# A change to a kernel

A Trainium2 kernel in Tile for eight cores. Each change is traced through the code before it is run; then its result is given, and at the end why.

## The inputs

From the reference program:

~~~python
kernel_name = 'mk_decoder_postln_d1_seqx_r8_d3d1ed'
~~~

The reference program's inputs, by name, type and shape, before any split over the cores:

~~~text
x: bfloat16 [64, 64, 256]
ctx_2048: bfloat16 [64, 64, 256]
L0_attn_qkv_w: bfloat16 [768, 256]
L0_attn_qkv_b: bfloat16 [768]
L0_attn_out_w: bfloat16 [256, 256]
L0_attn_out_b: bfloat16 [256]
L0_attn_alibi_slopes: bfloat16 [16]
L0_xattn_Wh: bfloat16 [2, 128, 128]
L0_xattn_wg_w: bfloat16 [256, 256]
L0_xattn_wo_w: bfloat16 [256, 256]
L0_xattn_gn_gamma: bfloat16 [256]
L0_xattn_gn_beta: bfloat16 [256]
L0_ffn_gate_w: bfloat16 [64, 256]
L0_ffn_experts_w1: bfloat16 [64, 176, 256]
L0_ffn_experts_w2: bfloat16 [64, 256, 176]
L0_ffn_shared_gate_up: bfloat16 [704, 256]
L0_ffn_shared_down: bfloat16 [256, 352]
~~~

## The kernel

This version passes the check below. Parts that the changes do not touch are left out, as marked.

~~~python
import contextlib
import functools
import math
import ml_dtypes
import numpy as np
import concourse.bass as bass
import concourse.tile as tile
from concourse import mybir
from concourse.libnrt import ArmIdentity, get_dma_mask_from_physical
AXES = ("core_a", "core_b", "hbm")
BF = mybir.dt.bfloat16
F32 = mybir.dt.float32
ALU = mybir.AluOpType
ACT = mybir.ActivationFunctionType
AX = mybir.AxisListType
NEG = -1.0e9
def input_shard_spec():
    return {
        "x": (AXES, None, None),
        "ctx_2048": (AXES, None, None),
        "L0_ffn_experts_w1": (AXES, None, None),
        "L0_ffn_experts_w2": (AXES, None, None),
    }
def _tables():
# ... lines 25 to 33 left out
    on = np.zeros((128, 2, 32))
# ... lines 35 to 38 left out
    row = np.arange(128)[:, None, None, None, None, None]
    jj, c, b2, bp, kk = np.ix_(np.arange(4), np.arange(2), np.arange(2), np.arange(2), np.arange(64))
# ... lines 41 to 45 left out
    t2["later"] = np.tile(np.where((p[:, None] >= 64) & (idx_[None, :] < p[:, None] - 64), 1.0, 0.0), (1, 2))
    t2["wq"] = np.where((p[:, None] - 32) // 8 == 0, 1.0, np.tile(-idx_[None, :], (128, 2)))
# ... lines 48 to 56 left out
    D = np.where(expo[None] <= 0, gam[:, None, None] ** expo[None], 0.0)
    D = D / np.sqrt(D.sum(-1))[:, None, :] / math.sqrt(128.0)
# ... lines 59 to 68 left out
        res.append((np.concatenate(parts, axis=1).astype(dt), offs))
    return res
def kernel(tc, ins, outs):
    nc = tc.nc
    out = outs[0]
    GROUPS = [list(range(8))]
    tabs = _tables()
    dram = [nc.inline_tensor(tb, name="tbl%d" % i) for i, (tb, _) in enumerate(tabs)]
    with contextlib.ExitStack() as outer:
# ... lines 78 to 87 left out
        def ps(dt=F32):
            return pp.tile([128, 512 if dt == F32 else 1024], dt, name="ps", tag="b%d" % next(taken))
        def pw(dt=F32):
            return [ps(dt), ps(dt)]
        nc.scalar.preload_act_table_set("natural_log_exp_and_others")
        wall = cp.tile([128, 8, 5888], BF, name="wall")
        sall = cp.tile([128, 8, 64], F32, name="sall")
        x_sb = ep.tile([128, 4, 256], BF, name="x_sb", tag="g7")
        nc.sync.dma_start(out=x_sb[:], in_=ins["x"][:, :, :].rearrange("b (s t) d -> (b s) t d", t=4))
        Ts = [(cp if i in (0, 2, 3) else ep).tile([128, tb.shape[1]], BF if i < 3 else F32, name="T%d" % i) for i, (tb, _) in enumerate(tabs)]
        TO = {n: (i, a, b) for i, (_, o) in enumerate(tabs) for n, (a, b) in o.items()}
        def tb_(n):
            i, a, b = TO[n]
            return Ts[i][:, a:b]
        nc.scalar.dma_start(out=Ts[0][:], in_=dram[0][:, :])
        wqkv = ep.tile([128, 6, 256], BF, name="wqkv", tag="g12")
# ... lines 104 to 106 left out
        slop = ep.tile([128, 8], BF, name="slop")
        for r_ in range(2):
            nc.scalar.dma_start(out=slop[64 * r_:64 * r_ + 64], in_=ins["L0_attn_alibi_slopes"][r_::2].rearrange("(o n) -> o n", o=1).broadcast_to([64, 8]))
        rows = ep.tile([6, 128], BF, name="rows")
        nc.scalar.dma_start(out=rows[:], in_=ins["L0_attn_qkv_b"][:].rearrange("(m p) -> m p", p=128))
        nc.sync.dma_start(out=Ts[3][:], in_=dram[3][:, :])
        sl24 = ep.tile([56, 2], BF, name="sl24")
        nc.scalar.dma_start(out=sl24[32:56, :], in_=ins["L0_attn_alibi_slopes"][:].rearrange("(g n r) -> g n r", g=1, r=2).broadcast_to([3, 8, 2]))
        nc.sync.dma_start(out=Ts[1][:], in_=dram[1][:, :])
        RmX = ep.tile([128, 2, 128], BF, name="RmX")
# ... lines 117 to 119 left out
        orow = ep.tile([1, 256], BF, name="orow")
        nc.sync.dma_start(out=orow[:], in_=ins["L0_attn_out_b"][:].rearrange("(o n) -> o n", o=1))
        outw = ep.tile([128, 2, 256], BF, name="outw")
        nc.sync.dma_start(out=outw[:], in_=ins["L0_attn_out_w"][:, :].rearrange("(c p) h -> p c h", p=128))
        bvr = ep.tile([1, 256], BF, name="bvr")
        nc.scalar.dma_start(out=bvr[:], in_=ins["L0_attn_qkv_b"][512:768].rearrange("(o n) -> o n", o=1))
        gate = ep.tile([64, 256], BF, name="gate")
        nc.sync.dma_start(out=gate[:], in_=ins["L0_ffn_gate_w"][:, :])
        ctx_sb = ep.tile([128, 4, 256], BF, name="ctx_sb")
        nc.sync.dma_start(out=ctx_sb[:], in_=ins["ctx_2048"][:, :, :].rearrange("(t b) s d -> (b s) t d", b=2))
        wh = ep.tile([128, 2, 128], BF, name="wh")
        nc.sync.dma_start(out=wh[:], in_=ins["L0_xattn_Wh"][:, :, :].rearrange("h d e -> d h e"))
        w1a = ep.tile([128, 8, 256], BF, name="w1a", tag="g4")
        w1b = ep.tile([96, 4, 256], BF, name="w1b")
        w1d = ins["L0_ffn_experts_w1"]
        nc.sync.dma_start(out=w1a[:], in_=w1d[:, 0:128, :].rearrange("a i h -> i a h"))
        for e2 in range(2):
            nc.sync.dma_start(out=w1b[48 * e2:48 * e2 + 48], in_=w1d[e2::2, 128:176, :].rearrange("a i h -> i a h"))
        w2n = cp.tile([128, 2, 8, 176], BF, name="w2n", tag="g6")
        for c in range(2):
            nc.sync.dma_start(out=w2n[:, c, :, :], in_=ins["L0_ffn_experts_w2"][:, c * 128:(c + 1) * 128, :].rearrange("a p i -> p a i"))
        wg = ep.tile([128, 2, 256], BF, name="wg")
        nc.sync.dma_start(out=wg[:], in_=ins["L0_xattn_wg_w"][:, :].rearrange("(c p) h -> p c h", p=128))
        wo = ep.tile([128, 2, 256], BF, name="wo")
        nc.sync.dma_start(out=wo[:], in_=ins["L0_xattn_wo_w"][:, :].rearrange("(c p) h -> p c h", p=128))
        gnb = ep.tile([128, 2, 256], BF, name="gnb")
        nc.sync.dma_start(out=gnb[:, 0, :], in_=ins["L0_xattn_gn_gamma"][:].rearrange("(o n) -> o n", o=1).broadcast_to([128, 256]))
        nc.sync.dma_start(out=gnb[:, 1, :], in_=ins["L0_xattn_gn_beta"][:].rearrange("(o n) -> o n", o=1).broadcast_to([128, 256]))
        sgu = cp.tile([128, 2, 3, 256], BF, name="sgu")
# ... lines 149 to 152 left out
        sdn = cp.tile([128, 2, 352], BF, name="sdn")
# ... lines 154 to 156 left out
        ones = cp.tile([1, 128], BF, name="ones")
        nc.vector.memset(ones[:], 1.0)
        onec = cp.tile([128, 1], BF, name="onec")
        nc.vector.memset(onec[:], 1.0)
        vP = ep.tile([128, 4, 8, 64], BF, name="vP", tag="g5")
        nc.gpsimd.memset(vP[:], 0.0)
        eps = cp.tile([128, 2], F32, name="eps")
        nc.gpsimd.memset(eps[:, 0:1], 1e-5)
        nc.gpsimd.memset(eps[:, 1:2], 1e-3)
        mhalf = cp.tile([128, 1], F32, name="mhalf")
        nc.gpsimd.memset(mhalf[:], -0.5)
        ev = [0]
        latest = {}
        def evac(out_ap, in_ap, eng=None):
            ev[0] += 1
            e = eng or ("v" if ev[0] % 2 else "s")
            latest[e] = nc.vector.tensor_copy(out_ap, in_ap) if e == "v" else nc.scalar.copy(out_ap, in_ap)
        def trans(dst, s):
            np_ = s.shape[0]
            nc.tensor.transpose(dst, s, ident[0:np_, 0:np_])
        order = contextlib.ExitStack()
        order.enter_context(tc.manual_schedule(engines={mybir.EngineType.PE}))
        warm = ep.tile([128, 512], BF, name="warm", tag="g2")
        nc.vector.memset(warm[:], 0.0)
        wt = pw()
        for _ in range(5):
            nc.tensor.matmul(wt[0][:], lhsT=warm[:, 0:128], rhs=warm[:], start=True, stop=True)
        def keep_clock(dst, n, src):
            for _ in range(n):
                nc.tensor.matmul(dst, lhsT=ident, rhs=src, start=True, stop=True, skip_group_check=True)
        xT = ep.tile([128, 2, 512], BF, name="xT", tag="g8")
# ... lines 188 to 192 left out
        wqT = ep.tile([128, 2, 6, 128], BF, name="wqT", tag="g14")
        def qkv_t(mp):
            t = ps(BF)
            tv = t[:, 0:512].rearrange("p (c m n) -> p c m n", c=2, m=2)
            for m2 in range(2):
                for c in range(2):
                    trans(tv[:, c, m2], wqkv[:, mp * 2 + m2, c * 128:(c + 1) * 128])
            evac(wqT[:, :, mp * 2:mp * 2 + 2, :], tv, "vss"[mp])
# ... lines 201 to 204 left out
        bcol = ep.tile([128, 6], F32, name="bcol")
        nc.vector.tensor_copy(bcol[:], tb[:, 0:6])
        qbs = ep.tile([128, 2, 2], F32, name="qbs")
# ... lines 208 to 210 left out
        qE = ep.tile([128, 2, 8, 2, 64], BF, name="qE", tag="g3")
        kT = ep.tile([128, 2, 512], BF, name="kT", tag="g11")
# ... lines 213 to 231 left out
        wmine = cp.tile([128, 5888], BF, name="wmine", tag="g0")
# ... lines 233 to 235 left out
        def weights1(g, e_, one):
            m2 = slice(2 * g, 2 * g + 2)
            for hc in range(2):
                t = one(BF)
                for a in range(4):
                    trans(t[:, a * 128:(a + 1) * 128], w1a[:, 4 * g + a, hc * 128:(hc + 1) * 128])
                for m in range(2):
                    trans(t[:, 512 + m * 96:608 + m * 96], w1b[:, 2 * g + m, hc * 128:(hc + 1) * 128])
                yield
                evac(wm1[:, hc, m2, 0:256], t[:, 0:512].rearrange("p (m n) -> p m n", m=2), e_[hc])
                evac(wm1[:, hc, m2, 256:352], t[:, 512:704].rearrange("p (m n) -> p m n", m=2), e_[hc])
                yield
        def send_w(sem, *cols, after=None):
            for lo, hi in cols:
                cc.remote_dma_broadcast_einops(wall[:, :, lo:hi], wmine[:, lo:hi], remote_sem=cc.sems[sem], repeat="R p f -> S p R f")
                if after is not None:
                    tc.add_manual_dep(cc.last_trigger.ins, after.ins.name, mybir.DependencyInfo(mybir.DependencyClass.Sync, mybir.DependencyReason.DATA), reason="rank loads first")
            cc.wait_inc(cc.sems[sem], 16 * len(cols), acquire=[wall[:, :, lo:hi] for lo, hi in cols])
        def weights2(g, eng, one):
            t = one(BF)
            for a in range(4):
                for c in range(2):
                    trans(t[:, (a * 2 + c) * 128:(a * 2 + c + 1) * 128], w2n[:, c, 4 * g + a, 0:128])
            yield
            for m in range(2):
                evac(wm2[:, 2 * g + m, 0:512], t[:, m * 512:(m + 1) * 512], eng)
            yield
        def weights3(g, eng, one):
            t = one(BF)
            for m in range(2):
                for c in range(2):
                    for e2 in range(2):
                        nc.tensor.transpose(t[64 * e2:64 * e2 + 48, m * 256 + c * 128:m * 256 + (c + 1) * 128], w2n[:, c, 4 * g + 2 * m + e2, 128:176],
                                            ident, tile_position=(0, 64 * e2))
            yield
            for e2 in range(2):
                P = slice(64 * e2, 64 * e2 + 48)
                evac(wm2[P, 2 * g:2 * g + 2, 512:768], t[P, 0:512].rearrange("p (m n) -> p m n", m=2), eng)
            yield
        biasS = ep.tile([128, 4, 2, 64], BF, name="biasS")
        tmpS = ep.tile([128, 4, 2, 64], F32, name="tmpS", tag="g13")
# ... lines 277 to 281 left out
        P = slice(32, 56)
        v32 = ep.tile([56, 2, 64], F32, name="v32")
        lo32 = ep.tile([56, 2, 64], F32, name="lo32")
        hi = ep.tile([56, 2, 64], BF, name="hi")
# ... lines 286 to 293 left out
        mneg = ep.tile([128, 2, 4, 2, 4], BF, name="mneg")
# ... lines 295 to 309 left out
        PT = ep.tile([128, 4, 2, 2, 2, 2, 64], BF, name="PT", tag="g2")
        selm = tb_("selm").rearrange("p (j c b n) -> p j c b n", j=4, c=2, b=2)
        def scores_t(hf):
            tt_ = [ps() for jj in range(4)]
            for c in range(2):
                for b2 in range(2):
                    for bp in range(2):
                        b = hf * 4 + b2 * 2 + bp
                        for jj in range(4):
                            rp = slice(32 * jj, 32 * jj + 32)
                            o = tt_[jj][64 * bp:64 * bp + 64, (c * 2 + b2) * 128:(c * 2 + b2 + 1) * 128]
                            nc.tensor.matmul(o, lhsT=kT[rp, c, b * 64:(b + 1) * 64], rhs=qE[rp, c, b].rearrange("p r q -> p (r q)"),
                                             start=c == 0 and b2 == 0, stop=False, skip_group_check=True, tile_position=(32 * jj, 64 * bp))
            return tt_
        def row_max(hf):
            mt = ps(BF)
            nc.tensor.transpose(mt[0:32, 0:128], mneg[:, hf].rearrange("p j c b -> p (j c b)"), ident)
            with tc.high_priority():
                evac(RmX[0:32, hf, :], mt[0:32, 0:128], "sv"[hf])
        def soft(hf, tt_, jjs=range(4)):
            for jj in jjs:
                for c in range(2):
                    for b2 in range(2):
                        nc.tensor.matmul(tt_[jj][:, (c * 2 + b2) * 128:(c * 2 + b2 + 1) * 128], lhsT=selm[:, jj, c, b2, :], rhs=RmX[:, hf, :], start=False, stop=True, skip_group_check=True)
                nc.scalar.activation(PT[:, jj, hf].rearrange("p c b r q -> p (c b r q)"), tt_[jj][:], ACT.Exp)
        y = cp.tile([128, 4, 256], BF, name="y")
# ... lines 336 to 356 left out
        oT = ep.tile([128, 2, 8, 64], BF, name="oT", tag="g10")
        onesP = tb_("onesP").rearrange("p (r n) -> p r n", r=2)
        def pv_half(hf, banks_):
            db = [bk[:, 0:256] for bk in banks_]
            ob = [bk[:, 256:512] for bk in banks_]
            for par_ in range(2):
                for jj in range(4):
                    for bp in range(2):
                        P = slice(64 * bp, 64 * bp + 64)
# ... lines 366 to 369 left out
            for c in range(2):
                for b2 in range(2):
                    for par_ in range(2):
                        for jj in range(4):
                            for bp in range(2):
                                P = slice(64 * bp, 64 * bp + 64)
# ... lines 376 to 379 left out
            for bp in range(2):
                rc = wp.tile([128, 256], F32, name="rc", bufs=4)
# ... lines 382 to 399 left out
        owT = ep.tile([128, 2, 256], BF, name="owT")
        gT = cp.tile([128, 2, 64], BF, name="gT")
# ... lines 402 to 405 left out
        for hc in range(2):
            trans(t[:, 512 + hc * 64:576 + hc * 64], gate[:, hc * 128:(hc + 1) * 128])
        whT = ep.tile([128, 2, 128], BF, name="whT")
# ... lines 409 to 414 left out
        cT = ep.tile([128, 2, 512], BF, name="cT", tag="g12")
        def ctx_t(c):
            t = ps(BF)
            for tt in range(4):
                trans(t[:, tt * 128:(tt + 1) * 128], ctx_sb[:, tt, c * 128:(c + 1) * 128])
            evac(cT[:, c], t[:, 0:512], "v")
# ... lines 421 to 423 left out
        whh = ep.tile([128, 2, 128], BF, name="whh")
# ... lines 425 to 437 left out
        def half_stats(pieces, e, nm):
            n = len(pieces)
            mv = wp.tile([128, n, 2], F32, name="mv" + nm)
            for i in range(n):
                st = wp.tile([128, 6], F32, name="st")
                nc.vector.bn_stats(st[:], pieces[i])
                latest["mv"] = nc.vector.bn_aggr(mv[:, i, :], st[:])
            r = wp.tile([128, n], F32, name="rstd" + nm)
            nc.scalar.activation(r[:], mv[:, :, 1], ACT.Ln, bias=eps[:, e:e + 1])
            nc.scalar.activation(r[:], r[:], ACT.Exp, scale=-0.5)
            return mv, r
        def normalize(dst, srcs, mv, r, engs, nm):
            if "s" in engs:
                m = wp.tile([128, 2], F32, name="nmr" + nm)
                nc.vector.scalar_tensor_tensor(m[:], mv[:, :, 0], -1.0, r[:], ALU.mult, ALU.mult)
            for i in range(2):
                if engs[i] == "v":
                    nc.vector.tensor_scalar(dst[i], srcs[i], mv[:, i, 0:1], r[:, i:i + 1], ALU.subtract, ALU.mult)
                else:
                    latest["n"] = nc.scalar.activation(dst[i], srcs[i], ACT.Identity, bias=m[:, i:i + 1], scale=r[:, i:i + 1])
        for t in range(4):
            for c in range(2):
                nc.tensor.matmul(zs[t], lhsT=oTf[:, c, t::4], rhs=owT[:, c], start=False, stop=c == 1, skip_group_check=True)
        K2 = ep.tile([128, 2, 512], BF, name="K2", tag="g3")
        t_k2 = pw()
        for h in range(2):
            nc.tensor.matmul(t_k2[h][:], lhsT=whh[:, h], rhs=cT[:, h], start=True, stop=True)
        with tc.high_priority():
            evac(K2[:, 0], t_k2[0][:], "s")
        w2, w3 = weights2(0, "s", ps), weights3(0, "s", ps)
        next(w2)
        next(w3)
        keep_clock(t_k2[0][:], 3, cT[:, 0])
        x1b = ep.tile([128, 4, 256], BF, name="x1b")
        with tc.high_priority():
            sts = [half_stats(zs[2 * g:2 * g + 2], 0, "1") for g in range(2)]
            for g in range(2):
                normalize([x1b[:, 2 * g + i, :] for i in range(2)], zs[2 * g:2 * g + 2], *sts[g], "vs", "1")
        with tc.issue_after(latest["n"].ins):
            evac(K2[:, 1], t_k2[1][:], "s")
            next(w2)
            next(w3)
        x1T = ep.tile([128, 2, 4, 2, 64], BF, name="x1T", tag="g9")
# ... lines 481 to 484 left out
        for c in range(2):
# ... lines 486 to 488 left out
            for bh in range(2):
                with tc.high_priority():
                    evac(x1T[:, c, :, bh, :].rearrange("p b (s t) -> p t b s", t=4), tv[:, :, bh], "vs"[c])
        smine = ep.tile([128, 64], F32, name="smine")
        sp = ps()
        for b in range(8):
            for h in range(2):
                nc.tensor.matmul(sp[64 * h:64 * h + 64, 0:64], lhsT=K2[:, h, b * 64:(b + 1) * 64], rhs=x1T[:, h, b % 4, b // 4, :],
                                 start=b == 0, stop=b == 7, skip_group_check=True, tile_position=(0, 64 * h))
        nc.vector.tensor_tensor(smine[:], sp[:, 0:64], tb_("dnT"), ALU.mult)
        cc.remote_dma_broadcast_einops(sall[:], smine[:], remote_sem=cc.sems[4], repeat="R p f -> S p R f")
        sall_sent = cc.last_trigger.ins
# ... lines 501 to 503 left out
        Wga = ep.tile([128, 4, 256], BF, name="Wga", tag="g5")
        Wgm = ep.tile([128, 4, 256], BF, name="Wgm", tag="g3")
        Wbt = ep.tile([128, 4, 256], BF, name="Wbt", tag="g14")
        for half in range(2):
            t = ps()
            for t2 in range(2):
                tt = half * 2 + t2
                for c in range(2):
                    nc.tensor.matmul(t[:, t2 * 256:(t2 + 1) * 256], lhsT=x1T[:, c, tt].rearrange("p h s -> p (h s)"), rhs=wg[:, c, :], start=t2 == 0 and c == 0, stop=c == 1, skip_group_check=True)
            nc.scalar.activation(Wga[:, half * 2:half * 2 + 2].rearrange("p t n -> p (t n)"), t[:], ACT.Relu)
        V = ep.tile([128, 2, 512], BF, name="V", tag="g13")
        t = pw()
        for b in range(8):
            for h in range(2):
                nc.tensor.matmul(t[b // 4][64 * h:64 * h + 64, (b % 4) * 128:(b % 4 + 1) * 128], lhsT=cT[:, h, b * 64:(b + 1) * 64], rhs=wh[:, h, :],
                                 start=b % 4 == 0, stop=True, skip_group_check=True, tile_position=(0, 64 * h))
        for bh in range(2):
            evac(V[:, bh], t[bh][:], "vs"[bh])
        with tc.issue_after(w_sent):
            nc.gpsimd.tensor_tensor(Wbt[:], Wga[:], gnb[:, 1, :].unsqueeze(1).to_broadcast([128, 4, 256]), ALU.mult)
        for _ in weights1(1, "ss", ps):
            pass
# ... lines 526 to 529 left out
        early_ps.close()
        pa = outer.enter_context(tc.psum_pool(name="pa", bufs=1, reuse_waits="tile"))
        pr = outer.enter_context(tc.psum_pool(name="pr", bufs=4, reuse_waits="tile"))
        mid = contextlib.ExitStack()
        pc = mid.enter_context(tc.psum_pool(name="pc", bufs=1, reuse_waits="tile"))
        banks, turn = [pr] * 4, [0]
        def rot(dt=F32):
            turn[0] += 1
            pool = banks[turn[0] % len(banks)]
            return pool.tile([128, 512 if dt == F32 else 1024], dt, name="rot", tag="rot")
        w3 = weights3(1, "v", lambda dt: pa.tile([128, 1024], dt, name="w3", tag="acc1"))
        next(w3)
        ssum = ep.tile([128, 64], F32, name="ssum")
# ... lines 543 to 545 left out
        AT = ep.tile([128, 64], BF, name="AT")
        sneg = ep.tile([128, 64], F32, name="sneg")
        nc.vector.tensor_scalar(sneg[:], ssum[:], -1.0, 1.0, ALU.mult, ALU.max)
        at = nc.vector.tensor_tensor(AT[:], ssum[:], sneg[:], ALU.max)
        hp.__exit__(None, None, None)
        ob = pc.tile([128, 2, 2, 2, 128], F32, name="ob")
        for g in range(2):
            for bh in range(2):
                for h in range(2):
                    P = slice(64 * h, 64 * h + 64)
                    nc.tensor.matmul(ob[64 * bh:64 * bh + 64, h, g], lhsT=AT[P, :], rhs=V[P, bh, g * 256:(g + 1) * 256], start=g == 0, stop=True, skip_group_check=True, tile_position=(64 * h, 64 * bh))
        sguT = cp.tile([128, 2, 2, 352], BF, name="sguT")
        sdT = cp.tile([128, 3, 256], BF, name="sdT")
        tsg = []
        def shared_w1(*hcs):
            for hc in hcs:
                t = rot(BF)
                for g in range(2):
                    for k in range(3):
                        n = 128 if k < 2 else 96
                        trans(t[:, g * 352 + k * 128:g * 352 + k * 128 + n], sgu[0:n, g, k, hc * 128:(hc + 1) * 128])
                tsg.append(t)
        def shared_w2():
            t = rot(BF)
            tv = t[:, 0:768].rearrange("p (k h) -> p k h", k=3)
            for k in range(3):
                n = 128 if k < 2 else 96
                for c in range(2):
                    trans(tv[0:n, k, c * 128:(c + 1) * 128], sdn[:, c, k * 128:k * 128 + n])
            nc.scalar.copy(sdT[:, 0:2], tv[:, 0:2])
            nc.scalar.copy(sdT[0:96, 2], tv[0:96, 2])
        G = ep.tile([128, 4, 256], BF, name="G", tag="g11")
        dg = ep.tile([128, 4, 128], BF, name="dg", tag="Rm")
        with tc.high_priority():
            with tc.issue_after(at.ins):
                for half in range(2):
                    nc.vector.tensor_tensor(Wgm[:, half * 2:half * 2 + 2], Wga[:, half * 2:half * 2 + 2], gnb[:, 0, :].unsqueeze(1).to_broadcast([128, 2, 256]), ALU.mult)
            mv, r = half_stats([ob[:, :, t // 2, t % 2] for t in range(4)], 1, "g")
            for t in range(4):
              with tc.issue_after(latest["mv"].ins):
                latest["G"] = nc.vector.scalar_tensor_tensor(G[:, t].rearrange("p (h e) -> p h e", h=2), ob[:, :, t // 2, t % 2], mv[:, t, 0:1], Wgm[:, t].rearrange("p (h e) -> p h e", h=2), ALU.subtract, ALU.mult)
                nc.scalar.activation(dg[:, t, :], ident, ACT.Copy, scale=r[:, t:t + 1])
        with tc.issue_after(latest["G"].ins), tc.high_priority():
            next(w3)
        w3_out = latest["v"]
        GT = ep.tile([128, 2, 2, 4, 64], BF, name="GT", tag="g8")
        GTf = GT[:].rearrange("p c h b s -> p c (h b s)")
        x2b = cp.tile([128, 4, 256], BF, name="x2b")
        x2T = cp.tile([128, 2, 2, 2, 128], BF, name="x2T")
        zt = [pa.tile([128, 256], F32, name="z", tag="acc0")]
        keep_clock(zt[0][:], 5, cT[:, 0, 0:256])
        mid.close()
        pr2 = outer.enter_context(tc.psum_pool(name="pr2", bufs=2, reuse_waits="tile"))
        gts = []
        for c in range(2):
            t = rot()
            for j in range(4):
                nc.tensor.matmul(t[:, j * 128:j * 128 + 128], lhsT=Wbt[:, j, c * 128:c * 128 + 128], rhs=ident, start=j == 0, stop=False, skip_group_check=True)
            gts.append(t)
        shared_w1(0, 1)
        for t in range(4):
            for c in range(2):
                nc.tensor.matmul(gts[c][:, t * 128:(t + 1) * 128], lhsT=G[:, t, c * 128:c * 128 + 128], rhs=dg[:, t], start=False, stop=True, skip_group_check=True)
        for c in range(2):
            with tc.issue_after(w3_out.ins) if c == 0 else contextlib.nullcontext(), tc.high_priority():
                evac(GT[:, c].rearrange("p h b s -> p b h s"), gts[c][:].rearrange("p (b h s) -> p b h s", b=4, h=2), "vs"[c])
        zt.append(pa.tile([128, 256], F32, name="z", tag="acc1"))
        zs = [z[:] for z in zt]
        for i in range(2):
            nc.tensor.matmul(zs[i], lhsT=ident, rhs=x1b[:, i, :], start=True, stop=False, skip_group_check=True)
        for i in range(2):
            zt.append(pr2.tile([128, 512], F32, name="rot", tag="rot"))
            zs.append(zt[-1][:, 0:256])
            nc.tensor.matmul(zs[2 + i], lhsT=ident, rhs=x1b[:, 2 + i, :], start=True, stop=False, skip_group_check=True)
        def z_out(t):
            for c in range(2):
                nc.tensor.matmul(zs[t], lhsT=GTf[:, c, t::4], rhs=wo[:, c, :], start=False, stop=c == 1, skip_group_check=True)
        with tc.issue_after(latest["s"].ins):
            for hc in range(2):
                for gu in range(2):
                    nc.scalar.copy(sguT[:, hc, gu], tsg[hc][:, gu * 352:gu * 352 + 352])
        for i in range(4):
            z_out(i)
        keep_clock(rot()[:], 7, cT[:, 0])
        with tc.high_priority():
            sts = [half_stats(zs[2 * g:2 * g + 2], 0, "2") for g in range(2)]
            for g in range(2):
                normalize([x2b[:, 2 * g + i, :] for i in range(2)], zs[2 * g:2 * g + 2], *sts[g], "vs", "2")
        comb = cp.tile([128, 4, 64], BF, name="comb")
        mk = cp.tile([128, 4, 64], BF, name="mk")
        rk = cp.tile([128, 4, 64], BF, name="rk")
        cmax = cp.tile([1, 2, 32], F32, name="cmax")
        dp = outer.enter_context(tc.tile_pool(name="scratch", bufs=1, space=bass.MemoryType.DRAM))
        rts = [dp.tile([128, 2, 128], BF, name="rt%d" % g) for g in range(2)]
        lts, nms, m8s, ees, sms, rtb = {}, {}, {}, {}, {}, {}
        def x2_t(g):
            t = rot(BF)
            for c in range(2):
                for i in range(2):
                    trans(t[:, (c * 2 + i) * 128:(c * 2 + i + 1) * 128], x2b[:, 2 * g + i, c * 128:(c + 1) * 128])
            evac(x2T[:, g].rearrange("p c i n -> p (c i n)"), t[:, 0:512], "vs"[g])
        def logits(g):
            lt = rot()
            lts[g] = lg = lt[:, 0:128].rearrange("p (i e) -> p i e", i=2)
            for i in range(2):
                for c in range(2):
                    nc.tensor.matmul(lg[:, i], lhsT=x2T[:, g, c, i, :], rhs=gT[:, c, :], start=i == 0 and c == 0, stop=c == 1, skip_group_check=True)
            m8s[g] = m8 = wp.tile([128, 2, 8], F32, name="m8")
            with tc.issue_after(latest["sel"].ins) if g else contextlib.nullcontext():
                for i in range(2):
                    nc.vector.max(m8[:, i, :], lg[:, i])
            nm = wp.tile([128, 2], F32, name="nm8")
            latest["nm"] = nc.vector.tensor_scalar(nm[:], m8[:, :, 0], -1.0, None, ALU.mult)
            nms[g] = nm
        def chosen(g):
            nc.vector.tensor_tensor(mk[:, 2 * g:2 * g + 2], lts[g], m8s[g][:, :, 5:6].to_broadcast([128, 2, 64]), ALU.is_ge)
        def exps(g):
            lg, m8, nm = lts[g], m8s[g], nms[g]
            ees[g] = ee = wp.tile([128, 2, 64], F32, name="ee")
            sms[g] = sm = wp.tile([128, 2], F32, name="sm")
            e6 = wp.tile([128, 6], F32, name="e6")
            for i in range(2):
                nc.scalar.activation(ee[:, i], lg[:, i], ACT.Exp, bias=nm[:, i:i + 1])
                latest["e"] = nc.scalar.activation(e6[:], m8[:, i, 0:6], ACT.Exp, bias=nm[:, i:i + 1], accum_out=sm[:, i:i + 1])
        def ranks(g):
            mkf = mk[:, 2 * g:2 * g + 2].rearrange("p i e -> p (i e)")
            rtb[g] = rt = rot()
            nc.tensor.matmul(rt[:, 0:128], lhsT=tb_("tri"), rhs=mkf, start=True, stop=True, skip_group_check=True)
            nc.vector.tensor_copy(rk[:, 2 * g:2 * g + 2].rearrange("p i e -> p (i e)"), rt[:, 0:128])
        def ranks_t(g):
            mkf = mk[:, 2 * g:2 * g + 2].rearrange("p i e -> p (i e)")
            rt = rtb[g]
            nc.tensor.matmul(rt[:, 128:256], lhsT=mkf, rhs=tb_("tri"), start=False, stop=True, skip_group_check=True)
            nc.tensor.matmul(rt[0:1, 256:384], lhsT=onec[:], rhs=mkf, start=False, stop=True, skip_group_check=True)
        def weights(g):
            rc6 = wp.tile([128, 2], F32, name="rc6")
            nc.vector.reciprocal(rc6[:], sms[g][:])
            for i in range(2):
                nc.gpsimd.tensor_tensor(ees[g][:, i], ees[g][:, i], mk[:, 2 * g + i], ALU.mult)
                nc.gpsimd.tensor_tensor(comb[:, 2 * g + i], ees[g][:, i], rc6[:, i:i + 1].to_broadcast([128, 64]), ALU.mult)
        def publish(g):
            RT = wp.tile([128, 2, 128], BF, name="RT")
            nc.scalar.copy(RT[:, 0, :], rtb[g][:, 128:256])
            ct = rot(BF)
            trans(ct[:, 0:128], comb[:, 2 * g:2 * g + 2].rearrange("p i e -> p (i e)"))
            nc.vector.tensor_copy(RT[:, 1, :], ct[:, 0:128])
            nc.sync.dma_start(out=rts[g][:], in_=RT[:])
            nc.vector.tensor_reduce(cmax[:, g, :], rtb[g][0:1, 256:384].rearrange("p (i s e) -> p s i e", i=2, e=2), axis=AX.XY, op=ALU.max)
        fp = None
        iota = tb_("iota").rearrange("p (s e) -> p s e", s=32)
        slot = tb_("slot")
        w1v = wall[:, :, 0:2816].rearrange("p r (h m n) -> p r h m n", h=2, m=4)
        w2v = wall[:, :, 2816:5888].rearrange("p r (m n) -> p r m n", m=4)
        def build_sel(gr, rk_, x, sel=None, tiles=(0, 1)):
            g, q = gr
            if sel is None:
                sel = fp.tile([128, 2, 32, 16], BF, name="sel" + x, bufs=1 if x else 3)
            for i in tiles:
                latest["sel"] = nc.vector.tensor_tensor(sel[:, i], iota, rk_[:, 2 * g + i, 16 * q:16 * q + 16].unsqueeze(1).to_broadcast([128, 32, 16]), ALU.is_equal)
            return sel
        loads = []
        def load_ranks(gr, x):
            g, q = gr
            rb = fp.tile([128, 8, 2, 128], BF, name="rb" + x, bufs=1 if x else 3)
            src = rts[g][:].rearrange("(i q k j) w n -> q i k (j w n)", i=2, q=4, k=2)[q]
            for i in range(2):
                for k in range(2):
                    p = 64 * i + 32 * k
                    loads.append(nc.sync.dma_start(out=rb[p:p + 32].rearrange("p j w n -> p (j w n)"), in_=src[i, k].unsqueeze(0).to_broadcast([32, 2048])))
            return rb
        def sel_t(gr, rb, r, x):
            st = fp.tile([128, 8, 128], BF, name="selT" + x, bufs=1 if x else 2)
            latest["t"] = nc.vector.scalar_tensor_tensor(st[:], rb[:, :, 0, :], slot[:, r:r + 1], rb[:, :, 1, :], ALU.is_equal, ALU.mult)
            return st
        def gather(gr, sel, x, e_="vssv"):
            g, q = gr
            xg = fp.tile([128, 2, 16, 2, 32], BF, name="xg" + x, bufs=1 if x else 2)
            for i in range(2):
                for hc in range(2):
                    t = rot()
                    nc.tensor.matmul(t[:], lhsT=x2b[:, 2 * g + i, hc * 128:(hc + 1) * 128], rhs=sel[:, i].rearrange("p s e -> p (s e)"), start=True, stop=True)
                    evac(xg[:, hc, :, i, :], t[:].rearrange("p (s e) -> p e s", s=32), e_[2 * i + hc])
            latest["xg"] = latest["v"]
            return xg
        def w_of(q, e, hc):
            return w1v[:, e // 2, hc, q, :]
        def w2_of(q, e):
            return w2v[:, e // 2, q, :]
        def up_main(gr, xg, x):
            q = gr[1]
            hA = fp.tile([128, 16, 64], BF, name="hA" + x, bufs=1 if x else 2)
            for half in range(2):
                t = rot()
                for k in range(8):
                    e = half * 8 + k
                    for hc in range(2):
                        o = (e % 2) * 128
                        nc.tensor.matmul(t[:, k * 64:(k + 1) * 64], lhsT=w_of(q, e, hc)[:, o:o + 128], rhs=xg[:, hc, e].rearrange("p i s -> p (i s)"),
                                         start=k == 0 and hc == 0, stop=hc == 1, skip_group_check=True)
                latest["hA"] = nc.scalar.activation(hA[:, half * 8:half * 8 + 8, :].rearrange("p e n -> p (e n)"), t[:], ACT.Silu)
            return hA
        def up_tail(gr, xg, x):
            q = gr[1]
            hB = fp.tile([128, 8, 64], BF, name="hB" + x, bufs=1 if x else 2)
            t = rot()
            for k in range(8):
                for hc in range(2):
                    for e2 in range(2):
                        o = hc * 1408 + q * 352 + 256 + e2 * 48
                        nc.tensor.matmul(t[64 * e2:64 * e2 + 64, k * 64:(k + 1) * 64], lhsT=wall[:, k, o:o + 64], rhs=xg[:, hc, 2 * k + e2].rearrange("p i s -> p (i s)"),
                                         start=k == 0 and hc == 0, stop=hc == 1, skip_group_check=True, tile_position=(0, 64 * e2))
            nc.scalar.activation(hB[:].rearrange("p e n -> p (e n)"), t[:], ACT.Silu)
            return hB
        def down(gr, hA, hB, x):
            q = gr[1]
            ys = fp.tile([128, 4, 2, 256], BF, name="ys" + x, bufs=1 if x else 2)
            t = [[rot(), rot()] for kh in range(2)]
            for kk in range(4):
                for e2 in range(2):
                    for kp in range(2):
                        for i in range(2):
                            e = kp * 8 + kk * 2 + e2
                            p = 64 * i + 32 * kp
                            nc.tensor.matmul(t[kk // 2][e2][p:p + 32, kk % 2 * 256:(kk % 2 + 1) * 256], lhsT=hA[:, e, i * 32:(i + 1) * 32], rhs=w2_of(q, e)[:, e2 * 256:256 + e2 * 256],
                                             start=kk % 2 == 0, stop=False, skip_group_check=True, tile_position=(0, p))
            for kk in range(4):
                for kp in range(2):
                    for i in range(2):
                        for e2 in range(2):
                            k = kp * 4 + kk
                            p = 64 * i + 32 * kp
                            P = slice(64 * e2, 64 * e2 + 48)
                            nc.tensor.matmul(t[kk // 2][e2][p:p + 32, kk % 2 * 256:(kk % 2 + 1) * 256], lhsT=hB[P, k, i * 32:(i + 1) * 32], rhs=w2_of(q, 2 * k)[P, 512:768],
                                             start=False, stop=True, skip_group_check=True, tile_position=(64 * e2, p))
                if kk % 2:
                    for e2 in range(2):
                        evac(ys[:, kk - 1:kk + 1, e2, :], t[kk // 2][e2][:].rearrange("p (k n) -> p k n", k=2), "vs"[e2])
            return ys
        def combine(gr, st, ys, last=False):
            g = gr[0]
            for j in range(8):
                for i in range(2):
                    P = slice(64 * i, 64 * i + 64)
                    nc.tensor.matmul(acc[i][:, g], lhsT=st[P, j, :], rhs=ys[P, j // 2, j % 2, :], start=False, stop=last and j == 7, skip_group_check=True, tile_position=(64 * i, 0))
        def routed(grs, rk_, r, x="", extra={}, after={}, late={}, last={}):
            sels, rbs = {}, {}
            def prep(n):
                if n < len(grs):
                    sels[n] = build_sel(grs[n], rk_, x)
            def prep2(n):
                if n < len(grs):
                    rbs[n] = load_ranks(grs[n], x)
            sels[0] = build_sel(grs[0], rk_, x, tiles=(0,))
            yield
            build_sel(grs[0], rk_, x, sels[0], (1,))
            yield
            xg = gather(grs[0], sels[0], x, "vvvs")
            yield
            with tc.issue_after(latest["xg"].ins):
                prep(1)
            prev = None
            for n, gr in enumerate(grs):
                for f in extra.get(n, ()):
                    f()
                hA = up_main(gr, xg, x)
                for f in after.get(n, ()):
                    f()
                nxg = gather(grs[n + 1], sels[n + 1], x) if n + 1 < len(grs) else None
                hB = up_tail(gr, xg, x)
                for f in late.get(n, ()):
                    f()
                prep2(n)
                for f in last.get(n, ()):
                    f()
                xg = nxg
                ys = down(gr, hA, hB, x)
                if prev:
                    combine(*prev)
                with tc.issue_after(latest["t"].ins) if n == 1 else contextlib.nullcontext():
                    prep(n + 2)
                prev = (gr, sel_t(gr, rbs[n], r, x), ys)
                yield
            combine(*prev)
            yield
        hss = {}
        def shared_mm(g, k, p_):
            n = 128 if k < 2 else 96
            for gu in range(2):
                for hc in range(2):
                    nc.tensor.matmul(p_[0:n, gu * 256:(gu + 1) * 256], lhsT=sguT[:, hc, gu, k * 128:k * 128 + n], rhs=x2T[:, g, hc].rearrange("p i n -> p (i n)"),
                                     start=gu == 0 and hc == 0, stop=hc == 1, skip_group_check=True)
            return p_
        def shared_up(g, k, p_=None):
            n = 128 if k < 2 else 96
            p_ = p_ or shared_mm(g, k, rot())
            sg = fp.tile([128, 256], BF, name="sg")
            nc.scalar.activation(sg[0:n], p_[0:n, 0:256], ACT.Silu)
            hss[g, k] = hs_ = fp.tile([128, 256], BF, name="hs", bufs=3)
            nc.vector.tensor_tensor(hs_[0:n], sg[0:n], p_[0:n, 256:512], ALU.mult)
        def residual(g):
            for i in range(2):
                nc.tensor.matmul(acc[i][:, g], lhsT=ident, rhs=x2b[:, 2 * g + i, :], start=g == 0, stop=False, skip_group_check=True)
        def shared_down(g, k):
            n = 128 if k < 2 else 96
            for i in range(2):
                nc.tensor.matmul(acc[i][:, g], lhsT=hss[g, k][0:n, i * 128:(i + 1) * 128], rhs=sdT[0:n, k, :], start=False, stop=False, skip_group_check=True)
        early.close()
        fp = outer.enter_context(tc.sbuf_pool(name="ffn", bufs=2, reuse_waits="tile"))
        part = functools.partial
        def w_late():
            send_w(3, (4352, 5888), after=loads[-1])
        def up_down(ups, downs):
            for gk in downs:
                shared_down(*gk)
            for gk in ups:
                shared_up(*gk)
# ... lines 862 to 864 left out
        steps = routed([(g, 2 * qh + q) for qh in range(2) for g in range(2) for q in range(2)], rk, 0, "", extra, {0: [lambda: mid1()]}, {0: [part(publish, 1), lambda: mid2()]}, {0: [shared_w2], 1: [w_late, lambda: cctx.__exit__(None, None, None)]})
        banks.extend([pr2] * 2)
        with tc.high_priority():
            x2_t(0)
            su = [pa.tile([128, 512], F32, name="su", tag="acc0")]
# ... lines 870 to 881 left out
            weights(0)
            with tc.issue_after(latest["e"].ins):
                next(steps)
            tl = wp.tile([128, 1], BF, name="tl")
            with tc.issue_after(latest["s"].ins):
                tli = nc.scalar.activation(tl[:], ees[1][:, 1, 0:1], ACT.Silu)
            su.append(shared_mm(0, 1, pa.tile([128, 512], F32, name="su", tag="acc1")))
# ... lines 889 to 891 left out
        def mid1():
            ranks_t(1)
            weights(1)
        def mid2():
            with tc.issue_after(latest["hA"].ins):
                for k in range(2):
                    shared_up(0, k, su[k])
            acc.extend(pa.tile([128, 2, 256], F32, name="acc%d" % i, tag="acc%d" % i) for i in range(2))
        acc = []
        yall = cp.tile([128, 8, 1024], BF, name="yall", tag="g0")
        for n in range(7):
# ... lines 903 to 906 left out
        over = cp.tile([1, 32], F32, name="over")
        nc.vector.tensor_tensor(over[:], cmax[:, 0], cmax[:, 1], ALU.max)
        c1 = cp.tile([1, 1], F32, name="c1")
        nc.vector.tensor_reduce(c1[:], over[:], axis=AX.X, op=ALU.max)
        ci = cp.tile([1, 2], mybir.dt.int32, name="ci")
        nc.vector.tensor_copy(ci[:, 0:1], c1[:])
        call = nc.values_load(ci[:, 0:1], min_val=0, max_val=128)
        with tc.If(call > 32, preferred_fallthrough_block=False):
            past = fp.tile([1, 32], F32, name="past", bufs=1)
# ... lines 916 to 918 left out
            turns = nc.values_load(ci[:, 1:2], min_val=0, max_val=32)
            wf = wall[:].rearrange("p r n -> p (r n)")
            with tc.For_i(0, turns) as _:
                t8 = fp.tile([1, 8], F32, name="t8", bufs=1)
                i8 = fp.tile([1, 8], mybir.dt.uint32, name="i8", bufs=1)
# ... lines 924 to 930 left out
                wx = fp.tile([128, 1472], BF, name="wx", bufs=1)
# ... lines 932 to 934 left out
                for e2 in range(2):
                    P = slice(64 * e2, 64 * e2 + 48)
                    xh = fp.tile([128, 2, 512], BF, name="xh", bufs=1)
                    for k, (K, n, c0) in enumerate(((slice(0, 128), 128, e2 * 128), (P, 48, 256 + e2 * 48))):
                        t = rot()
                        for g in range(2):
                            for hc in range(2):
                                nc.tensor.matmul(t[K, g * 256:(g + 1) * 256], lhsT=wx[:, hc * 352 + c0:hc * 352 + c0 + n], rhs=x2T[:, g, hc].rearrange("p i n -> p (i n)"),
                                                 start=g == 0 and hc == 0, stop=hc == 1, skip_group_check=True, tile_position=(0, K.start))
                        nc.scalar.activation(xh[K, k], t[K], ACT.Silu)
                    wv = fp.tile([128, 4, 1], F32, name="wv", bufs=1)
                    nc.vector.scalar_tensor_tensor(wv[:], rk[:, :, bass.ds(p_ * 2 + e2, 1)], -96.0, comb[:, :, bass.ds(p_ * 2 + e2, 1)], ALU.is_ge, ALU.mult)
                    yo = fp.tile([128, 4, 256], BF, name="yo", bufs=1)
                    for t in range(4):
                        yb = rot()
                        nc.tensor.matmul(yb[:, 0:256], lhsT=xh[:, 0, t * 128:(t + 1) * 128], rhs=wx[:, 704 + e2 * 256:960 + e2 * 256], start=True, stop=False)
                        nc.tensor.matmul(yb[:, 0:256], lhsT=xh[P, 1, t * 128:(t + 1) * 128], rhs=wx[P, 1216:1472], start=False, stop=True, tile_position=(64 * e2, 0))
                        nc.vector.tensor_scalar(yo[:, t], yb[:, 0:256], wv[:, t], None, ALU.mult)
                        nc.tensor.matmul(acc[t % 2][:, t // 2], lhsT=ident, rhs=yo[:, t], start=False, stop=False, skip_group_check=True)
                nc.vector.memset(over[:, bass.ds(p_, 1)], 0.0)
        ov = out[:, :, :].rearrange("(r b) (s t) d -> (b s) r t d", r=8, t=4)
        def ln3(g, on_act):
            mv = wp.tile([128, 2, 2], F32, name="mv3")
            r = wp.tile([128, 2], F32, name="rstd3")
            for i in range(2):
                st = wp.tile([128, 6], F32, name="st3")
                nc.vector.bn_stats(st[:], acc[i][:, g])
                nc.vector.bn_aggr(mv[:, i, :], st[:])
            if on_act:
                nc.scalar.activation(r[:], mv[:, :, 1], ACT.Ln, bias=eps[:, 0:1])
                nc.scalar.activation(r[:], r[:], ACT.Exp, scale=-0.5)
            else:
                nc.vector.tensor_scalar(r[:], mv[:, :, 1], 1e-5, None, ALU.add)
                nc.gpsimd.tensor_tensor(r[:], r[:], mhalf[:].to_broadcast([128, 2]), ALU.pow)
            m = wp.tile([128, 1], F32, name="nmr3")
            nc.vector.scalar_tensor_tensor(m[:], mv[:, 1, 0:1], -1.0, r[:, 1:2], ALU.mult, ALU.mult)
            nc.scalar.activation(y[:, 2 * g + 1, :], acc[1][:, g], ACT.Identity, bias=m[:], scale=r[:, 1:2])
            nc.vector.tensor_scalar(y[:, 2 * g, :], acc[0][:, g], mv[:, 0, 0:1], r[:, 0:1], ALU.subtract, ALU.mult)
        def send(g, go):
            H = slice(512 * g, 512 * g + 512)
            for arm in tc.SwitchCoreId([mybir.EngineType.Pool], n=128):
# ... lines 976 to 978 left out
                for t in go if rank else ():
                    T = slice(256 * t, 256 * t + 256)
                    cc.remote_dma(yall[:, rank, T], y[:, t, :], remote_sem=cc.sems[g], pid=dst.pnc, routing_id=dst.rid,
                                  dma_engine_mask=get_dma_mask_from_physical(arm.pa.phys, dst.phys))
                if rank == 0 and g == 0:
                    cc.wait_entry_barrier(synchronizes=[yall[:]])
                if rank == 0:
                    total = 2 * sum(bin(get_dma_mask_from_physical(c.pa.phys, dst.phys)).count("1") for c in chip if c.logical % 8)
                    cc.wait_inc(cc.sems[g], total, acquire=[yall[:, :, H]])
            nc.sync.dma_start(out=ov[:, 0, 2 * g:2 * g + 2, :].rearrange("p t d -> p (t d)"), in_=y[:, 2 * g:2 * g + 2, :].rearrange("p t d -> p (t d)"))
            nc.sync.dma_start(out=ov[:, 1:8, 2 * g:2 * g + 2, :].rearrange("p r t d -> p r (t d)"), in_=yall[:, 1:8, H])
        with tc.collective(replica_groups=GROUPS, shared_outs=[yall[:]], sems=2) as cc:
            with tc.high_priority():
                ln3(0, False)
            with tc.manual_schedule(engines={mybir.EngineType.PE}):
                for _ in steps:
                    pass
            with tc.issue_after(latest["s"].ins):
                nc.scalar.preload_act_table_set("natural_log_exp_and_others")
            send(0, [0, 1])
# ... lines 999 to 1001 left out
~~~

## The check

Each version is built for the chip and then run in the instruction-level simulator with its race detector on. The run must end, and the outputs must be finite and agree with the reference within bounds. A version can fail by a data race, a semaphore race, a deadlock, NaN or inf, wrong values, a read of memory that it has not written, or a refusal by the build. The simulator fills memory that was never written with NaN and refuses most reads of bytes that still belong to an earlier tile. Tile gives a tile its slot at its first write; tiles of one tag take their slots in the order in which the code first writes them, while other ready work may be reordered; a deadlock over slots is found when the kernel is built. The race detector takes semaphore waits and drains, with what follows from them, as order. Queue order serves between TensorE's matmuls and transposes, except in the row-tile case below; on another engine it does not order a compute instruction's write after an earlier compute instruction's read, whatever the distance. It also counts as data races, when nothing orders them, two engines on one PSUM bank and 32-partition quadrant, reads included; two matmuls from different row tiles of one tiling mode into one bank and quadrant; and two Pool instructions in which different Q7 cores both read or both write the same 16 partitions, the cores being counted from each operand's start partition. A wait on an engine's compute instruction covers its earlier compute instructions. Most reads of SBUF or PSUM bytes last written under another tensor's name are refused, padding included.

## Change 1, to the kernel above

~~~diff
--- before.py
+++ after.py
@@ -706,16 +706,14 @@
         loads = []
         def load_ranks(gr, x):
             g, q = gr
-            rb = fp.tile([128, 8, 2, 128], BF, name="rb" + x, bufs=1 if x else 3)
-            src = rts[g][:].rearrange("(i q k j) w n -> q i k (j w n)", i=2, q=4, k=2)[q]
-            for i in range(2):
-                for k in range(2):
-                    p = 64 * i + 32 * k
-                    loads.append(nc.sync.dma_start(out=rb[p:p + 32].rearrange("p j w n -> p (j w n)"), in_=src[i, k].unsqueeze(0).to_broadcast([32, 2048])))
+            rb = fp.tile([128, 2, 4, 2, 128], BF, name="rb" + x, bufs=1 if x else 3)
+            src = rts[g][:].rearrange("(i q k j) w n -> q k i (j w n)", i=2, q=4, k=4)[q]
+            for k in range(4):
+                loads.append(nc.sync.dma_start(out=rb[32 * k:32 * k + 32].rearrange("p i j w n -> p i (j w n)"), in_=src[k].unsqueeze(0).to_broadcast([32, 2, 1024])))
             return rb
         def sel_t(gr, rb, r, x):
-            st = fp.tile([128, 8, 128], BF, name="selT" + x, bufs=1 if x else 2)
-            latest["t"] = nc.vector.scalar_tensor_tensor(st[:], rb[:, :, 0, :], slot[:, r:r + 1], rb[:, :, 1, :], ALU.is_equal, ALU.mult)
+            st = fp.tile([128, 2, 4, 128], BF, name="selT" + x, bufs=1 if x else 2)
+            latest["t"] = nc.vector.scalar_tensor_tensor(st[:], rb[:, :, :, 0, :], slot[:, r:r + 1], rb[:, :, :, 1, :], ALU.is_equal, ALU.mult)
             return st
         def gather(gr, sel, x, e_="vssv"):
             g, q = gr
@@ -758,35 +756,31 @@
             return hB
         def down(gr, hA, hB, x):
             q = gr[1]
-            ys = fp.tile([128, 4, 2, 256], BF, name="ys" + x, bufs=1 if x else 2)
-            t = [[rot(), rot()] for kh in range(2)]
-            for kk in range(4):
-                for e2 in range(2):
-                    for kp in range(2):
-                        for i in range(2):
-                            e = kp * 8 + kk * 2 + e2
-                            p = 64 * i + 32 * kp
-                            nc.tensor.matmul(t[kk // 2][e2][p:p + 32, kk % 2 * 256:(kk % 2 + 1) * 256], lhsT=hA[:, e, i * 32:(i + 1) * 32], rhs=w2_of(q, e)[:, e2 * 256:256 + e2 * 256],
-                                             start=kk % 2 == 0, stop=False, skip_group_check=True, tile_position=(0, p))
-            for kk in range(4):
-                for kp in range(2):
-                    for i in range(2):
-                        for e2 in range(2):
-                            k = kp * 4 + kk
-                            p = 64 * i + 32 * kp
-                            P = slice(64 * e2, 64 * e2 + 48)
-                            nc.tensor.matmul(t[kk // 2][e2][p:p + 32, kk % 2 * 256:(kk % 2 + 1) * 256], lhsT=hB[P, k, i * 32:(i + 1) * 32], rhs=w2_of(q, 2 * k)[P, 512:768],
-                                             start=False, stop=True, skip_group_check=True, tile_position=(64 * e2, p))
-                if kk % 2:
-                    for e2 in range(2):
-                        evac(ys[:, kk - 1:kk + 1, e2, :], t[kk // 2][e2][:].rearrange("p (k n) -> p k n", k=2), "vs"[e2])
+            ys = fp.tile([128, 2, 4, 256], BF, name="ys" + x, bufs=1 if x else 2)
+            t = [[rot() for i in range(2)] for jh in range(2)]
+            def mm(j, i, k, rows, lhsT, rhs, start, stop):
+                nc.tensor.matmul(t[j // 2][i][32 * k:32 * k + 32, j % 2 * 256:(j % 2 + 1) * 256], lhsT=lhsT[:, i * 32:(i + 1) * 32], rhs=rhs,
+                                 start=start, stop=stop, skip_group_check=True, tile_position=(rows, 32 * k))
+            for j in range(4):
+                for turn_ in range(2):
+                    for k in range(4):
+                        for rh in range(2):
+                            e, R = 4 * k + j, slice(64 * rh, 64 * rh + 64)
+                            mm(j, rh ^ turn_, k, 64 * rh, hA[R, e, :], w2_of(q, e)[R, e % 2 * 256:e % 2 * 256 + 256], j % 2 == 0 and turn_ == 0, False)
+            for jh in range(2):
+                for turn_ in range(2):
+                    for k in range(4):
+                        for rh in range(2):
+                            e, P = 4 * k + 2 * jh + rh, slice(64 * rh, 64 * rh + 48)
+                            mm(2 * jh + rh, rh ^ turn_, k, 64 * rh, hB[P, e // 2, :], w2_of(q, e)[P, 512:768], False, True)
+                for i in range(2):
+                    evac(ys[:, i, 2 * jh:2 * jh + 2, :], t[jh][i][:].rearrange("p (k n) -> p k n", k=2), "vs"[i])
             return ys
         def combine(gr, st, ys, last=False):
             g = gr[0]
-            for j in range(8):
+            for j in range(4):
                 for i in range(2):
-                    P = slice(64 * i, 64 * i + 64)
-                    nc.tensor.matmul(acc[i][:, g], lhsT=st[P, j, :], rhs=ys[P, j // 2, j % 2, :], start=False, stop=last and j == 7, skip_group_check=True, tile_position=(64 * i, 0))
+                    nc.tensor.matmul(acc[i][:, g], lhsT=st[:, i, j, :], rhs=ys[:, i, j, :], start=False, stop=last and j == 3, skip_group_check=True)
         def routed(grs, rk_, r, x="", extra={}, after={}, late={}, last={}):
             sels, rbs = {}, {}
             def prep(n):
~~~

### Trace

1. The hunks in order.
 - `load_ranks`: `rb` becomes `[128, 2, 4, 2, 128]`; the DRAM view of `rts[g]` becomes `(i q k j)` with k=4, j=4; four DMAs, one per k, replace the four over (i, k).
 - `sel_t`: `st` becomes `[128, 2, 4, 128]`, with 4-D operand views of `rb`.
 - `down`: `ys` becomes `[128, 2, 4, 256]`; four `rot()` PSUM tiles are indexed `t[jh][i]`; the hA matmuls are split in two 64-row halves; the hB loop and the evacuations are re-indexed.
 - `combine`: 8 half-height matmuls per i become 4 full-height ones, without `tile_position`.
 No semaphore, pool or tag is renamed.

2. Does the rank load still fetch the right rows? `rts[g]` is `[128, 2, 128]`, with row 64*i + expert. The new view has 2*4*4*4 = 128 rows. Index `[q]` leaves (k, i, (j w n)) with j*w*n = 4*2*128 = 1024. `src[k]` is `[2, 1024]`, broadcast to `[32, 2, 1024]`; the destination `rb[32k:32k+32]` viewed as `p i (j w n)` is `[32, 2, 1024]`. For q=1, k=2, i=1, j=3 the row is 64+16+8+3 = 91, that is tile i=1, expert 27 = 16*1 + 11, and 4k+j = 11. The four DMAs cover partitions 0-31, 32-63, 64-95, 96-127, so all of `rb` is written under its own name. The write of `rts[g]` by `publish` is a tracked tile access, unchanged. The loads stay at four per call, so `loads[-1]` in `w_late` still names the last of its call. This place closes.

3. Is `sel_t` legal and meaningful? `rb[:, :, :, 0, :]` has strides i 1024, j 256, n 1; since 4*256 = 1024, i and j fold into one dimension of 8, the same shape of access as before. `st` is contiguous. The scalar `slot[:, r:r + 1]` is `[128, 1]`. Its table is filled in lines left out. The old code used partition 64i+32k+s with slot s for both tiles and both k, and `iota` serves both tiles in `build_sel`; that is consistent with a slot repeating every 32 partitions, which is what 32k+s needs. No printed line contradicts it.

4. Space: `rb` was 8*2*128 = 2048 elements and is 2*4*2*128 = 2048; `st` is 1024 both times; `ys` is 2048 both times. The `bufs` are the same, so no growth.

5. PSUM slots: `t = [[rot() for i in range(2)] for jh in range(2)]` makes four calls in the order the old list did. First writes go at j=0 to `t[0][0]`, `t[0][1]`, then at j=2 to `t[1][0]`, `t[1][1]`: creation order. The last readers are the evacuations at the end of each jh. No new slot wait appears.

6. Index arithmetic in the hA loop. `mm(j, rh ^ turn_, k, 64 * rh, hA[R, e, :], ...)` with e = 4k+j. lhsT is `hA[R, e, i*32:i*32+32]`, 64 rows by 32 columns; rhs is `w2_of(q, e)[R, ...]` with rows R and columns chosen by e%2, as in the old code, where e2 was the parity of e. Both operands start at partition 64*rh, matching the row position; the output starts at 32k, matching the column position. Over the two turns each (j, i, k) gets rh=0 and rh=1, so the full 128-row contraction is made.

7. Accumulate bits: `start` is true for j%2 == 0 and turn_ 0. At j=0, k=0, rh=0 writes bank `t[0][0]`, quadrant 0, with start; rh=1 writes bank `t[0][1]`, quadrant 0, with start. Each bank and quadrant is cleared once. Turn 1 adds on the same columns 0-255; j=1 falls on columns 256-511 with clear bits and overwrites, then adds. In issue order the numbers come out right.

8. The hB loop: e = 4k+2jh+rh has parity rh, so P = 64*rh..64*rh+48 picks the half where `up_tail` put that parity; `hB[P, e // 2, :]` and `w2_of(q, e)[P, 512:768]` agree in the rank e//2. Column half (2jh+rh)%2 = rh. Every (j, i, k) gets its one tail product. Values agree again.

9. Now the row tiles. In the old hA loop the position was `(0, p)` with 128 rows, so there was one row tile; the old hB loop used `(64 * e2, p)` into `t[kk // 2][e2]`, so each 64-row tile had its own bank. Which banks does each row tile reach now? First trip, j=0, turn_=0, k=0: rh=0 (rows 0-63) writes `t[0][0]`, partitions 0-31; rh=1 (rows 64-127) writes `t[0][1]`, partitions 0-31. Within one turn, neighbours in the queue thus differ in bank. At turn_=1, k=0: rh=0 writes `t[0][1]`, quadrant 0, and rh=1 writes `t[0][0]`, quadrant 0. So bank `t[0][0]`, quadrant 0, columns 0-255 is written by row tile 0 and then, nine matmuls later, by row tile 64, both in the mode of 64 rows by 32 columns. The same repeats for every k.

10. Is there an order between those two? The matmuls between them are (k=0, rh=1), the six of k=1..3, and (turn 1, k=0, rh=0): all of the same 64-row mode, none spanning all rows, none followed by a wait. Both accesses are on TensorE, and for a pair of TensorE instructions Tile gives queue order only; the check does not take queue order across row tiles of one tiling mode in one bank and quadrant. The Trainium skill's page on PSUM says that different row tiles may not access one bank at the same time and that software must synchronise them; it reports an error or silently wrong sums when two meet in one bank and quadrant. The TensorE page says matmuls start and complete in program order, but it also describes tiles in distinct row groups running concurrently, so it gives no non-overlap of their PSUM writes. The `turn_` swap lengthens the distance but issues no semaphore wait. The suspicion stands.

11. Middle trip, j=1, turn_=0, k=2: rh=0 writes `t[0][0]`, quadrant 2, columns 256-511. The previous write there, j=0 turn 1 k=2, came from rh=1. Another cross-row pair without a wait. Last trip, hB with jh=1, turn_=1, k=3: rh=0 writes `t[1][1]`, quadrant 3, after turn 0's rh=1 wrote that bank and quadrant: the same again, in other columns.

12. Could slot or operand waits order them by accident? `hA` and `hB` are complete before their loops, and the weights were received earlier; a wait on ScalarE or on a DMA says nothing about an earlier matmul of this loop. The evacuations come only after both turns of a jh. No wait on TensorE's own semaphore lies between the turns.

13. `combine`: `st[:, i, j, :]` is K=128, M=128; `ys[:, i, j, :]` is `[128, 256]`; the sum over partitions 32k+s and over j covers all 16 experts, into `acc[i][:, g]`. It is now a full-height matmul like `residual` and `shared_down`, so no row tiles meet there. The evacuations `ys[:, i, 2 * jh:2 * jh + 2, :]` write all of `ys`. This place closes.

14. Weighing: values, shapes, space and slots hold. The fault met first is in `down`, on every call from the first group on: two 64-row tiles accumulate into one bank and 32-partition quadrant with queue order alone. The forecast is a data race reported on PSUM in the hA loop.

Verdict before the run: it fails with a data race (chance of passing: 12 in 100).

### Result

The version failed with a data race.

~~~text
concourse.bass_interp.WorkerRaceCondition: Worker process crashed during simulation: 1 (exit code 1), 5 (exit code 1), 6 (exit code 1), 8 (exit code 1)
Worker 1 raised bass_rust.PsumBankConflict: PSUM bank conflict (core 0): PE WRITE(rot_1318) and the earlier PE WRITE(rot_1318) both use PSUM bank 2, partitions 0-31, and nothing orders them: the earlier instruction is PE instruction #1376 and engine PE is only synchronized with PE instructions through #1294. PSUM collision: two Tensor Engine matmuls from different row tiles (stationary operands at SBUF partitions 64 and 0, tiling mode 64x32) write the same PSUM bank quadrant (partitions 0-31 and 0-31) without ordering. The PE array runs different row tiles of one tiling mode concurrently; on t [cut]
Prior Instruction I-1322 :  PE Matmult wait:S[DVE_88]>=108 out=[dt.float32@rot_1318_set:[[512, 32], [1, 256]]] in=[dt.bfloat16@wall_107_set+3017472:[[47104, 64], [1, 256]], dt.bfloat16@hA_1192_set+65568:[[1024, 64], [1, 32]]] start_tensor_calc=True stop_tensor_calc=False tile_size=(64, 32) tile_position=(64, 0) ldweights=False  layer=timed_kernel
Current Instruction I-1329 :  PE Matmult out=[dt.float32@rot_1318_set:[[512, 32], [1, 256]]] in=[dt.bfloat16@wall_107_set+2816:[[47104, 64], [1, 256]], dt.bfloat16@hA_1192_set+32:[[1024, 64], [1, 32]]] start_tensor_calc=False stop_tensor_calc=False tile_size=(64, 32) tile_position=(0, 0) ldweights=False  layer=timed_kernel
Prior Instruction Traceback:
File "kernel.py", line 897, in kernel
next(steps)
File "kernel.py", line 815, in routed
ys = down(gr, hA, hB, x)
File "kernel.py", line 769, in down
mm(j, rh ^ turn_, k, 64 * rh, hA[R, e, :], w2_of(q, e)[R, e % 2 * 256:e % 2 * 256 + 256], j % 2 == 0 and turn_ == 0, False)
~~~

## Trying a fix

Steps 9 and 10 hold. I-1322 and I-1329 are `j=0`, `k=0` on `t[0][1]` (`rot_1318`), seven instructions apart. Full-height hA matmuls end that clash. Step 11's hB clash needs banks indexed by `j % 2`, one per row tile.

~~~diff
--- before.py
+++ after.py
@@ -758,14 +758,13 @@
             q = gr[1]
             ys = fp.tile([128, 2, 4, 256], BF, name="ys" + x, bufs=1 if x else 2)
-            t = [[rot() for i in range(2)] for jh in range(2)]
+            t = [[rot() for i in range(2)] for rh in range(2)]
             def mm(j, i, k, rows, lhsT, rhs, start, stop):
-                nc.tensor.matmul(t[j // 2][i][32 * k:32 * k + 32, j % 2 * 256:(j % 2 + 1) * 256], lhsT=lhsT[:, i * 32:(i + 1) * 32], rhs=rhs,
+                nc.tensor.matmul(t[j % 2][i][32 * k:32 * k + 32, j // 2 * 256:(j // 2 + 1) * 256], lhsT=lhsT[:, i * 32:(i + 1) * 32], rhs=rhs,
                                  start=start, stop=stop, skip_group_check=True, tile_position=(rows, 32 * k))
             for j in range(4):
-                for turn_ in range(2):
+                for i in range(2):
                     for k in range(4):
-                        for rh in range(2):
-                            e, R = 4 * k + j, slice(64 * rh, 64 * rh + 64)
-                            mm(j, rh ^ turn_, k, 64 * rh, hA[R, e, :], w2_of(q, e)[R, e % 2 * 256:e % 2 * 256 + 256], j % 2 == 0 and turn_ == 0, False)
+                        e = 4 * k + j
+                        mm(j, i, k, 0, hA[:, e, :], w2_of(q, e)[:, e % 2 * 256:e % 2 * 256 + 256], j < 2, False)
             for jh in range(2):
                 for turn_ in range(2):
@@ -774,6 +773,7 @@
                             e, P = 4 * k + 2 * jh + rh, slice(64 * rh, 64 * rh + 48)
                             mm(2 * jh + rh, rh ^ turn_, k, 64 * rh, hB[P, e // 2, :], w2_of(q, e)[P, 512:768], False, True)
+            for rh in range(2):
                 for i in range(2):
-                    evac(ys[:, i, 2 * jh:2 * jh + 2, :], t[jh][i][:].rearrange("p (k n) -> p k n", k=2), "vs"[i])
+                    evac(ys[:, i, rh::2, :], t[rh][i][:].rearrange("p (k n) -> p k n", k=2), "vs"[i])
             return ys
         def combine(gr, st, ys, last=False):
~~~

Every hB matmul of row tile `64 * rh` now writes only `t[rh][i]`, and hA uses one row tile. `j < 2` starts each bank and quadrant once. Four tiles, already live together after hA, keep their creation order. Both evacuations of a bank pair now follow all hB matmuls, and `rh::2` fills `ys` completely. The remaining risk is the strided write, the left-out `slot` table, or a fault hidden behind the first; none looks strong. Chance of passing: 85 in 100.

The patched version passed the check.

The run confirms that the check accepts the two edits together: hA at row position 0, and banks indexed by `j % 2` for the tails. Neither edit was run alone, and the patched version was not run on a chip. The patch cures the fault. It gives up the 64-row split of hA and the evacuation of the `jh=0` half before the `jh=1` tails; `load_ranks`, `sel_t` and `combine` keep the change.

## Why change 1 failed

The rule that decides the case is on the Trainium skill's PSUM page: different row tiles may not access one bank at the same time, and software must synchronise them. The message applies it to one tiling mode and one bank and quadrant, where the check does not take queue order as that synchronisation. Before the change, full-height hA matmuls and `t[kk // 2][e2]` for the tails at `64 * e2` kept them apart. A chip may be exposed too: the page measured error 1004 at 4 or more columns per matmul, here 256, when such writes overlap.

The trace in hindsight. Steps 9 and 10 hold and decided it, and step 9 also names the bank of the pair that the message reports. The result settles step 10's doubt whether program order would serve: it does not in the check. Step 3 rested partly on lines of `_tables` that are left out, for the slot table; the patched version keeps the changed `load_ranks`, `sel_t` and `combine` and passed, so the check does not object to them. The hB pair of step 11 is not in the printed message; by the code it has the same fault, and the banks indexed by `j % 2` remove it.

To carry over. When matmuls run in row tiles, whether they accumulate one sum or write different columns, list for each PSUM bank and 32-partition quadrant which row positions write it. Two positions of one tiling mode on one such entry need a wait or an explicit drain between them, or one row position for both, or separate banks or quadrants; a swapped issue order gives none of these.
